# A change to a kernel

A Trainium2 kernel in raw Bass for eight cores. Each change is traced through the code before it is run; then its result is given, and at the end why.

## The inputs

From the reference program:

~~~python
kernel_name = 'mk_sandwich_d1_jaxref_2048_f50f7f'
~~~

The reference program's inputs, by name, type and shape, before any split over the cores:

~~~text
L0_attn_x: float32 [4, 4096, 2048]
L0_attn_wq: float32 [2048, 2048]
L0_attn_wk: float32 [2048, 2048]
L0_attn_wv: float32 [2048, 2048]
L0_attn_wo: float32 [2048, 2048]
L0_attn_fq1_w: float32 [128, 128]
L0_attn_fq1_b: float32 [128]
L0_attn_fq2_w: float32 [128, 128]
L0_attn_fq2_b: float32 [128]
L0_attn_fk1_w: float32 [128, 128]
L0_attn_fk1_b: float32 [128]
L0_attn_fk2_w: float32 [128, 128]
L0_attn_fk2_b: float32 [128]
L0_attn_norm_w: float32 [128]
L0_ffn_pweight: float32 [2048, 2048, 4]
L0_ffn_nweight: float32 [2048, 2048, 4]
L0_ffn_exps: float32 [4]
L0_ffn_bexps: float32 [4]
L0_ffn_mask_weight: float32 [4]
L0_ffn_scale: float32 [1]
L0_ffn_pbias: float32 [2048, 4]
L0_ffn_nbias: float32 [2048, 4]
L0_ffn_biasscale: float32 [1]
~~~

## The kernel

This version passes the check below. Parts that the changes do not touch are left out, as marked.

~~~python
import contextlib
import numpy as np
import ml_dtypes
import concourse.bass as bass
import concourse.mybir as mybir
from concourse.bass_utils import run_bass_kernel_spmd
F32 = mybir.dt.float32
BF16 = mybir.dt.bfloat16
AF = mybir.ActivationFunctionType
OP = mybir.AluOpType
AX = mybir.AxisListType
D = 2048
# ... lines 13 to 15 left out
TB = 4
NIC = 16
# ... lines 18 to 24 left out
T3_AT = {8: 0, 9: 1, 10: 2, 11: 3}
# ... lines 26 to 29 left out
PT_AT = {3: 0, 5: 1, 7: 2, 9: 3}
# ... lines 31 to 75 left out
def ring_plan():
# ... lines 77 to 88 left out
    def stage(name, t, fb):
        if name == "f":
            plan.append(("b", fb, False))
        for ic in range(16):
            plan.append((name, fb * 16 + ic, False))
    for f in range(NFS):
        t, h = f // H, f % H
        g, tb = v_part(f + 64)
# ... lines 97 to 126 left out
def build():
# ... lines 128 to 130 left out
    xo_d = din("xo", [2048, D])
    xp_d = din("xp", [2048, D])
# ... lines 133 to 143 left out
    out_d = nc.dram_tensor("out", [2048, D], F32, kind="ExternalOutput").ap()
    sc_w = {n: nc.dram_tensor("sc_w" + n, [64, 128, 1024], BF16, kind="Internal").ap()
            for n in "kqvof"}
    sc_bias = nc.dram_tensor("sc_bias", [2, D], BF16, kind="Internal").ap()
    sc_x2 = nc.dram_tensor("sc_x2", [2048, D], F32, kind="Internal").ap()
    trimask_d = nc.inline_tensor(np.triu(np.ones((128, 128))).astype(
        ml_dtypes.bfloat16), name="trimask").ap()
    with contextlib.ExitStack() as stack:
        def sbuf(name, shape, dt=F32):
            return stack.enter_context(nc.sbuf_tensor(name, shape, dt))
        def sem(name):
            return stack.enter_context(nc.semaphore(name))
        ln_h = [sbuf("ln_h0", [128, NIC * TILE], BF16), sbuf("ln_h1", [128, NIC * TILE], BF16)]
        ln_l = [sbuf("ln_l0", [128, NIC * TILE], BF16), sbuf("ln_l1", [128, NIC * TILE], BF16)]
        obuf = sbuf("obuf", [128, TB * D])
        abuf = sbuf("abuf", [128, TB * D])
        xs = sbuf("xs", [128, D])
# ... lines 161 to 170 left out
        on = sbuf("on", [128, 512])
# ... lines 172 to 196 left out
        xh = sbuf("xh", [128, D], BF16)
# ... lines 198 to 200 left out
        o_h = obuf[:, 0:4096].bitcast(BF16)
        o_l = obuf[:, 4096:8192].bitcast(BF16)
        xr = [xs[:], vb[:, 0:4096].bitcast(F32), vb[:, 4096:8192].bitcast(F32), st_f[:]]
        def turned(n):
            if n < 4:
                return ln_h[n % 2], ln_l[n % 2], ENDS["k", 16 * n - 17] if n >= 2 else 0
            if n in (4, 5):
                return ln_h[n % 2], ln_l[n % 2], ENDS["k", 16 * n - 17]
            if n in (6, 8, 10):
                t = (n - 6) // 2
                return ln_h[t % 2], ln_l[t % 2], ENDS["q", 64 + 16 * t + 15]
            if n in (7, 9):
                t = (n - 7) // 2
                return ln_h[t % 2], ln_l[t % 2], ENDS["f", t, 3, 0]
            return o_h, o_l, ENDS["o", 3, 3, 0]
        def row4(tb):
            return slice(tb * D, (tb + 1) * D)
        def result_of(name, n, tb):
# ... lines 219 to 221 left out
            return abuf[:, row4(tb)]
# ... lines 223 to 225 left out
        bkp = sc_f
        bpr, bnr, bex = xs[:, 0:64], xs[:, 64:128], xs[:, 128:132]
        b16, b16a, sgn, cnt = (xs[:, 160 + 16 * i:176 + 16 * i] for i in range(4))
        b16hl = [xs[:, 240 + 8 * i:248 + 8 * i].bitcast(BF16) for i in range(2)]
        outb = abuf[:, 6144:7168].bitcast(BF16), abuf[:, 6144:8192].bitcast(BF16)
        def acc_of(j):
            return on[:] if j < JOBS_AT[64, 0][0] else abuf[:, 7168:7680]
        PK = stack.enter_context(nc.psum_tensor("pk", [128, 512], F32))
        PQ = stack.enter_context(nc.psum_tensor("pq", [128, 512], F32))
        PV = stack.enter_context(nc.psum_tensor("pv", [128, 512], F32))
        PF = [stack.enter_context(nc.psum_tensor(f"pf{i}", [128, 512], F32)) for i in range(2)]
        PX = stack.enter_context(nc.psum_tensor("px", [128, 512], F32))
        PO = stack.enter_context(nc.psum_tensor("po", [128, 512], F32))
        PS = stack.enter_context(nc.psum_tensor("ps", [128, 512], F32))
        VP = (PV, PQ, PO, PS)
        WB = ((PK, PS, PX, PO), (PF[0], PF[1], PQ, PV))
        EA, EB = (PQ, PV, PF[0], PK), (PF[1], PX, PS, PO)
        END_BANKS = ((PS, PK, PQ, PV), (PK, PQ, PV, PF[0]), (PK, PF[1], PX, PS),
                     EA, EB, EA, EB, EA) + ((PF[1], PX), (PS, PO)) * 4
        x0h = [vb[:, tb * D:(tb + 1) * D] for tb in range(4)]
        ld_c = sem("ld_c")
        ld_x0 = [sem(f"ld_first{i}") for i in range(4)]
        ld_b = sem("ld_b")
        ld_x = [sem(f"ld_x{i}") for i in range(2)]
        ld_xs = sem("ld_xs")
        ld_xr = [sem(f"ld_xr{i}") for i in range(4)]
# ... lines 252 to 258 stand in the diff
        st_bg = sem("st_bg")
        st_bias = sem("st_bias")
        st_x2 = [sem(f"st_x2_{i}") for i in range(4)]
        st_out = sem("st_out")
        fm_sc = sem("fm_sc")
        fm_hi = sem("fm_hi")
        fm_lo = sem("fm_lo")
        co_sig = sem("co_sig")
        bi_clip = sem("bi_clip")
        bi_act = sem("bi_act")
        bi_val = sem("bi_val")
        ones_ok = sem("ones_ok")
        rg_use = sem("rg_use")
        rg_hi = sem("rg_hi")
        rg_lo = sem("rg_lo")
        bg_sig = sem("bg_sig")
        bg_free = sem("bg_free")
        bg_acc = sem("bg_acc")
        bg_hi = sem("bg_hi")
        bg_lo = sem("bg_lo")
        ln_var = sem("ln_var")
        ln_sd = sem("ln_sd")
        ln_x = sem("ln_x")
        ln_hi = sem("ln_hi")
        ln_lo = sem("ln_lo")
# ... lines 284 to 319 left out
        def stage(u):
            return abuf[:, (u % 3) * 2048:(u % 3 + 1) * 2048]
        def job_stage(u):
            buf = STAGING[u][0]
            return stage(buf) if buf < 3 else obuf[:, (buf - 1) * 2048:buf * 2048]
# ... lines 325 to 332 left out
        def _(sync):
            for tb in range(4):
                sync.dma_start(obuf[:, tb * D:(tb + 1) * D],
                               xp_d[tb * 128:(tb + 1) * 128, :]).then_inc(ld_x0[tb], 16)
            u = 0
            for n, (name, pid, own) in enumerate(PLAN):
# ... lines 339 to 345 left out
                        u += 1
                    continue
                sync.wait_ge(rg_use, n - R + 1)
                if n < len(SELF_BEFORE) + R:
                    sync.wait_ge(st_r[n % R], 16 * kept(n))
                m = STORED.get((name, pid), 0)
                if name in "kv" and n < ENDS["k", 32]:
                    sync.wait_ge(st_r[m % R], 16 * kept(m))
                if name == "q" and n < ENDS["q", 64]:
                    sync.wait_ge(st_bg, 16 * (1 + max(j for j, x in enumerate(JOBS)
                                                      if x[0] == "q")))
                if name == "b":
                    if n < ENDS["f", 0, 0, 0]:
                        sync.wait_ge(st_bias, 32)
                    sync.dma_start(piece(n)[0:2, 0:512], sc_bias[:, pid * 512:(pid + 1) * 512]
                                   ).then_inc(ld_r[n % R], 16)
                    continue
                if name in "of" and n < ENDS[name, 0, 0, 0]:
                    sync.wait_ge(st_bg, 16 * len(JOBS))
                sync.dma_start(piece(n), sc_w[name][pid]).then_inc(ld_r[n % R], 16)
            sync.wait_ge(st_out, 16 * 16)
            for tb in range(4):
                sync.wait_ge(st_x2[tb], 16 * 3)
        @block.gpsimd
        def _(gpsimd):
# ... lines 371 to 377 stand in the diff
                kind, i = JOBS[j]
                for k in range(loads_of(j)):
                    u = LOAD0[j] + k
                    buf, before, _ = STAGING[u]
                    if before >= 0:
                        gpsimd.wait_ge(bg_free, before + 1)
# ... lines 384 to 390 stand in the diff
                    else:
                        gpsimd.dma_start(job_stage(u).rearrange("p (j o) -> p j o", j=4),
                                         w_d[kind][4 * i:4 * i + 4].rearrange("j p o -> p j o")
                                         ).then_inc(ld_bg[buf], 16)
            def store_job(j):
                kind, i = JOBS[j]
                gpsimd.wait_ge(bg_lo, j + 1)
                if kind == "f":
                    gpsimd.dma_start(sc_w["f"][i], outb[0][:, 0:1024]).then_inc(st_bg, 16)
                else:
                    gpsimd.dma_start(
                        sc_w[kind][4 * i:4 * i + 4].rearrange("j p c -> p j c"),
                        outb[1].rearrange("p (j c) -> p j c", j=4)).then_inc(st_bg, 16)
            def load_xs(src, t, tb):
                row = t * TILE + tb * 128
                gpsimd.dma_start(xs[:], src[row:row + 128, :]).then_inc(ld_xs, 16)
            n_self = 0
            def store_pieces(first, last):
                nonlocal n_self
                for n in range(first, last):
                    name, pid, own = PLAN[n]
                    if own:
                        n_self += 1
                        gpsimd.wait_ge(rg_lo, n_self)
                        gpsimd.dma_start(sc_w[name][pid], piece(n)).then_inc(st_r[n % R], 16)
            for dst, src in ((bpr, pbias_d), (bnr, nbias_d), (bex, bexps_d)):
                gpsimd.dma_start(dst, src).then_inc(ld_b, 16)
            load_job(0)
            for s in range(-3, 64):
                t, h = s // H, s % H
                if s < 16:
                    store_pieces(ENDS["vp", s] - 4, ENDS["vp", s])
                if 0 <= s < 16:
                    store_pieces(ENDS["k", s] - 4, ENDS["k", s])
                if s >= 0 and h == 1:
                    load_ahead(t + 1, 0)
                    load_ahead(t + 1, 1)
                if s >= 0 and h in (5, 7):
                    load_ahead(t + 1, h // 2)
                for j in JOBS_AT.get((s, 0), []):
                    if j + 1 < len(JOBS):
                        load_job(j + 1)
                    store_job(j)
                if s == 16:
                    gpsimd.wait_ge(bi_val, 1)
                    for hl in range(2):
                        gpsimd.dma_start(sc_bias[hl].rearrange("(p j) -> p j", j=16),
                                         b16hl[hl]).then_inc(st_bias, 16)
            gpsimd.wait_ge(st_bias, 32)
            n_ln = 20
            for f in range(NFS):
                t, h = f // H, f % H
# ... lines 443 to 449 stand in the diff
                        n = 4 * (t - 1) + tb
                        gpsimd.wait_ge(x2_ok, n + 1)
                        row = (t - 1) * TILE + tb * 128
                        gpsimd.dma_start(sc_x2[row:row + 128, :],
                                         abuf[:, tb * D:(tb + 1) * D]).then_inc(st_x2[tb], 16)
                        if tb < 3:
                            load_xs(xo_d, t - 1, tb + 1)
                    if 1 <= t <= 2 and hs == 11:
                        gpsimd.wait_ge(st_x2[0], 16 * t)
                        load_xs(sc_x2, t - 1, 0)
                    if 1 <= t <= 2 and hs in N4_AT:
                        tb = N4_AT[hs]
                        n = 4 * (t - 1) + tb
                        gpsimd.wait_ge(y_ok, n + 1)
                        row = (t - 1) * TILE + tb * 128
                        gpsimd.dma_start(out_d[row:row + 128, :],
                                         abuf[:, tb * D:(tb + 1) * D]).then_inc(st_out, 16)
                        if tb < 3:
                            gpsimd.wait_ge(st_x2[tb + 1], 16 * t)
                            load_xs(sc_x2, t - 1, tb + 1)
                    if t >= 1 and hs in T3_AT:
                        n_ln += 1
                    if t < 3 and hs == 15:
                        load_xs(xo_d, t + 1, 0)
# ... lines 474 to 480 stand in the diff
                            if j + 1 < len(JOBS):
                                load_job(j + 1)
                            store_job(j)
            for tb in range(4):
                if tb in (1, 2):
                    gpsimd.wait_ge(o_mm, (0, 60, 64)[tb])
                if tb == 3:
                    gpsimd.wait_ge(sta, 128)
                row = 3 * TILE + tb * 128
                gpsimd.dma_start(xr[tb], xo_d[row:row + 128, :]).then_inc(ld_xr[tb], 16)
# ... lines 491 to 497 stand in the diff
                for tb in range(4):
                    gpsimd.wait_ge(y_ok, 4 * n + tb + 1)
                    row = n * TILE + tb * 128
                    gpsimd.dma_start(out_d[row:row + 128, :], result_of("f", n, tb)
                                     ).then_inc(st_out, 16)
        @block.tensor
        def _(tensor):
            rn = 0
            n_map = 0
            n_kv = 0
            copied = 0
            def mm3(out, lT_hi, lT_lo, r_hi, r_lo, start, stop):
                tensor.matmul(out, lT_hi, r_hi, start=start, stop=False)
                tensor.matmul(out, lT_hi, r_lo, start=False, stop=False)
                return tensor.matmul(out, lT_lo, r_hi, start=False, stop=stop)
            def take(name, pid):
                nonlocal rn
                n = rn
                rn += 1
                assert PLAN[n][0:2] == (name, pid)
                if SELF[n]:
                    tensor.wait_ge(rg_lo, self_count(n + 1))
                else:
                    tensor.wait_ge(ld_r[n % R], 16 * landed(n))
                return piece(n)
            def ln_of(t):
                return ln_h[t % 2], ln_l[t % 2]
            def values_part(s):
                g, q = v_part(s)
                lh, ll = ln_of(g // 4)
# ... lines 528 to 534 stand in the diff
                    for tb in range(4):
                        at = slice(ic * TILE + tb * 128, ic * TILE + (tb + 1) * 128)
                        e = mm3(VP[tb][:], lh[:, at], ll[:, at], w[:, 0:512], w[:, 512:1024],
                                ic == 0, ic == 15)
                    e.then_inc(rg_use, 1)
            def projection(bank, w, j, lh, ll):
                for i in range(4):
                    ic = 4 * j + i
                    at = slice(ic * TILE, (ic + 1) * TILE)
                    e = mm3(bank[:], w[:, i * 256:i * 256 + 128], w[:, i * 256 + 128:i * 256 + 256],
                            lh[:, at], ll[:, at], ic == 0, ic == 15)
                e.then_inc(rg_use, 1)
            def map_early(g):
                nonlocal n_map
                tensor.wait_ge(ks_lo, g + 1)
                tensor.wait_ge(fm_x, n_map)
                for c in range(4):
                    at = slice(c * 128, (c + 1) * 128)
                    e = mm3(PF[c // 2][:, (c % 2) * 256:(c % 2 + 1) * 256],
                            k_h[:, at], k_l[:, at], fmw_h[:, 256:512], fmw_l[:, 256:512],
                            c % 2 == 0, c % 2 == 1)
                e.then_inc(fm_mm, 1)
                n_map += 1
            def state_early(g):
                nonlocal n_kv
                vg = g // 4
                tensor.wait_ge(kts_lo, g + 1)
                tensor.wait_ge(vp_lo, 4 * (vg + 1))
                tensor.wait_ge(sta, g)
                vh, vl = vb_h[vg % 2], vb_l[vg % 2]
# ... lines 565 to 593 left out
            def stage_matmuls(name, n, fb, tbs, banks):
                nonlocal copied
                ah, al = (o_h, o_l) if name == "o" or n == 3 else ln_of(n)
                if name == "f":
                    bias = take("b", fb)[0:2, 0:512]
                    for i in range(len(tbs)):
                        e = tensor.matmul(banks[i][:], ones2[:], bias, start=True, stop=False)
                    e.then_inc(rg_use, 1)
                for ic in range(16):
                    w = take(name, fb * 16 + ic)
                    if name == "o" and fb == 0 and ic in (0, 15):
                        tensor.wait_ge(ld_o[ic % 2], 32 * (8 * n + 8))
                    for i, tb in enumerate(tbs):
                        at = slice(ic * TILE + tb * 128, ic * TILE + (tb + 1) * 128)
                        e = mm3(banks[i][:], ah[:, at], al[:, at], w[:, 0:512],
                                w[:, 512:1024], ic == 0 and name == "o", ic == 15)
                    e.then_inc(rg_use, 1)
                copied += len(tbs)
            def stages(f):
                for (name, n, fb, tbs) in STAGES_AT.get(f, []):
                    if fb == 0:
                        tensor.wait_ge(ks_lo, 65 + f)
                        tensor.wait_ge(sc_m, f - 1)
                        tensor.wait_ge(sta, n_kv)
                        tensor.wait_ge(o_n, f - 1)
                    elif fb == 1:
                        tensor.wait_ge(fm_x, n_map)
                        tensor.wait_ge(qs_lo, 1 + f)
                        tensor.wait_ge(vf_lo, f)
# ... lines 623 to 629 stand in the diff
                if f == 0:
                    state_early(63)
                if 1 <= f <= NFS:
                    tensor.wait_ge(qs_lo, f)
                    feature_map(1, q_h, q_l)
                if 2 <= f <= NFS + 1:
                    i = f - 2
                    g = 64 + i
                    vh, vl = vb_h[g // 4 % 2], vb_l[g // 4 % 2]
                    tensor.wait_ge(sc_lo, i + 1)
                    tensor.wait_ge(sts_lo, i + 1)
                    tensor.wait_ge(o_n, i)
                    for j in range(4):
                        at = slice(j * 128, (j + 1) * 128)
                        col = slice(j * 512 + (g % 4) * 128, j * 512 + (g % 4 + 1) * 128)
                        mm3(PO[:, at], qp_h[:, at], qp_l[:, at], sc_h[:, at], sc_l[:, at],
                            j == 0, False)
                        e = mm3(PO[:, at], sm_h[:, at], sm_l[:, at], vh[:, col], vl[:, col],
                                False, j == 3)
                    e.then_inc(o_mm, 1)
            def rest(f):
                nonlocal n_kv
                if f < NFS:
                    tensor.wait_ge(ks_lo, 64 + f + 1)
                    feature_map(0, k_h, k_l)
                if 1 <= f <= NFS:
                    i = f - 1
                    g = 64 + i
                    vg = g // 4
# ... lines 659 to 671 left out
                    tensor.wait_ge(sta, 64 + i)
                    if vg > 16:
                        tensor.wait_ge(vf_lo, 4 * (vg - 16))
                    vh, vl = vb_h[vg % 2], vb_l[vg % 2]
                    for j in range(4):
                        at = slice(j * 128, (j + 1) * 128)
                        col = slice(j * 512 + (g % 4) * 128, j * 512 + (g % 4 + 1) * 128)
                        e = mm3(PX[:, at], kt_h[:, at], kt_l[:, at], vh[:, col], vl[:, col],
                                j == 0, j == 3)
                    e.then_inc(kv_mm, 1)
                    n_kv += 1
            for f in range(NFS):
                t, h = f // H, f % H
                vg, vtb = v_part(f + 64)
                has_v = 1 <= f <= 60
                lh, ll = ln_of(t)
                vlh, vll = ln_of(vg // 4)
                def values(ic):
                    w = take("v", (vg % 4) * 16 + ic)
                    at = slice(ic * TILE + vtb * 128, ic * TILE + (vtb + 1) * 128)
                    mm3(PV[:], vlh[:, at], vll[:, at], w[:, 0:512], w[:, 512:1024],
                        ic == 0, ic == 15).then_inc(rg_use, 1)
                tensor.wait_ge(ks_lo, 64 + f)
                if has_v:
                    if f == 1:
                        tensor.wait_ge(vp_lo, 68)
# ... lines 698 to 704 stand in the diff
                        values(2 * j)
                        values(2 * j + 1)
                middle(f)
                if f == 0:
                    tensor.wait_ge(vp_lo, 68)
                tensor.wait_ge(qs_lo, f)
                for j in range(4):
                    if has_v:
                        values(8 + 2 * j)
                        values(9 + 2 * j)
                    projection(PQ, take("q", h * 4 + j), j, lh, ll)
                stages(f)
                if copied > 0:
                    tensor.wait_ge(wt_ev, copied)
                rest(f)
            e_banks = iter(zip(END_STAGES, END_BANKS))
            def next_stage():
                (name, n, fb, tbs), banks = next(e_banks)
                stage_matmuls(name, n, fb, tbs, banks)
            middle(64)
            tensor.wait_ge(ks_lo, 128)
# ... lines 726 to 732 stand in the diff
            tensor.wait_ge(fm_x, n_map)
            next_stage()
            middle(65)
            tensor.wait_ge(wt_ev, COPIED["f", 2, 1, 0])
            tensor.wait_ge(sta, n_kv)
            tensor.wait_ge(sc_m, 64)
            next_stage()
            rest(65)
            tensor.wait_ge(wt_ev, COPIED["f", 2, 2, 0])
            next_stage()
            tensor.wait_ge(wt_ev, COPIED["f", 2, 2, 3])
            tensor.wait_ge(o_n, 64)
            next_stage()
            for fb in range(2):
                tensor.wait_ge(wt_ev, COPIED["o", 3, fb, 3])
                next_stage()
            tensor.wait_ge(wt_ev, COPIED["o", 3, 2, 3])
            next_stage()
            before = [COPIED["o", 3, 3, 3]] * 2 + [COPIED["f", 3, fb, pair + 1]
                                                   for pair in (0, 2) for fb in range(4)]
# ... lines 753 to 759 stand in the diff
            n_ln = 0
            n_turn = 0
            n_root = 0
            n_self = 0
            n_sig = 0
            for dst, src in ((trimask[:], trimask_d), (fmb[:], fb_d),
                             (kqf[:], fm_d), (bkp[:], pb_d), (nw_sb[:], normw_d),
                             (cc[:], coef_d)):
                scalar.dma_start(dst, src).then_inc(ld_c, 16)
            def root():
                nonlocal n_root
                n_root += 1
# ... lines 772 to 797 stand in the diff
                name = PLAN[n][0]
                src = stage(u)[:, (n_self % 4) * 512:(n_self % 4 + 1) * 512]
                if n_self % 4 == 0:
                    scalar.wait_ge(ld_st[u % 3], 16 * (u // 3 + 1))
                if n >= R:
                    scalar.wait_ge(rg_use, n - R + 1)
                    scalar.wait_ge(st_r[n % R], 16 * kept(n - R))
                if name == "k":
                    scalar.copy(piece(n).rearrange("p (i hl o) -> p i hl o", i=4, hl=2)[:, :, 0, :],
                                src.rearrange("p (i o) -> p i o", i=4)).then_inc(rg_hi, 1)
                else:
                    scalar.copy(piece(n)[:, 0:512], src).then_inc(rg_hi, 1)
                n_self += 1
            def job_start(j):
                nonlocal n_sig
                kind, i = JOBS[j]
                u = LOAD0[j]
                if kind == "f":
                    for k in range(2):
                        scalar.wait_ge(ld_bg[STAGING[u + k][0]], 16 * STAGING[u + k][2])
                        scalar.activation(job_stage(u + k), job_stage(u + k), AF.Sigmoid,
                                          bias=0.0, scale=1.0).then_inc(bg_sig, 1)
                    n_sig += 2
                    return
                scalar.wait_ge(ld_bg[STAGING[u][0]], 16 * STAGING[u][2])
                if j > 0:
                    scalar.wait_ge(st_bg, 16 * j)
                if kind == "q":
                    scalar.copy(outb[1].rearrange("p (g hl o) -> p g hl o", g=16, hl=2)[:, :, 0, :],
# ... lines 827 to 830 left out
                        job_stage(u).rearrange("p (g o) -> p g o", g=4), AF.Copy, bias=0.0,
                        scale=nw_sb[:, 0:1]).then_inc(bg_hi, 1)
            def job_finish(j):
                if JOBS[j][0] == "f":
                    nf = sum(1 for x in JOBS[:j + 1] if x[0] == "f")
                    scalar.wait_ge(bg_acc, nf)
                    scalar.wait_ge(st_bg, 16 * j)
                    scalar.copy(outb[0][:, 0:512], acc_of(j)).then_inc(bg_hi, 1)
            def jobs_at(s, half):
                js = JOBS_AT.get((s, half), [])
                for j in js:
                    job_start(j)
                    if j != js[-1]:
                        job_finish(j)
            def jobs_end(s, half):
                js = JOBS_AT.get((s, half), [])
                if js:
                    job_finish(js[-1])
            def map_first(i, q):
                scalar.wait_ge(fm_mm, i + 1)
                scalar.wait_ge(fm_x, i)
                scalar.activation(f1b[:], PF[0][:], AF.Identity, bias=fmb[:, 2 - 2 * q:3 - 2 * q],
                                  scale=1.0).then_inc(fm_b, 1)
            for tb in range(5):
                if tb < 4:
# ... lines 856 to 862 stand in the diff
            scalar.wait_ge(fm_sc, 1)
            scalar.copy(fmw_h[:], kqf[:]).then_inc(fm_hi, 1)
            for s in range(-3, NPS + 1):
                t, h = s // H, s % H
                g, q = v_part(s)
                if 0 <= s < 16:
# ... lines 869 to 875 stand in the diff
                        scalar.wait_ge(kv_mm, 4 * g - 4)
                    for tb in range(4):
                        scalar.copy(vb_h[g % 2][:, tb * 512:(tb + 1) * 512], VP[tb][:]
                                    ).then_inc(vp_hi, 1)
                if s >= 1:
                    scalar.wait_ge(fm_x, s)
                    if s >= 2:
                        scalar.wait_ge(kv_mm, s - 1)
                    scalar.copy(kt_h[:], kqf[:]).then_inc(kts_hi, 1)
                if s < 12:
                    for n in range(ENDS["vp", s + 1] - 4, ENDS["vp", s + 1]):
                        piece_high(n)
                if 0 <= s < NPS:
                    if s == 15:
                        scalar.activation(cc[:, 0:4], cc[:, 0:4], AF.Sigmoid, bias=0.0, scale=1.0
                                          ).then_inc(co_sig, 1)
                        scalar.wait_ge(bi_clip, 1)
                        scalar.activation(sgn, b16, AF.Sign, bias=0.0, scale=1.0)
                        scalar.activation(b16a, b16, AF.Abs, bias=0.0, scale=15.0
                                          ).then_inc(bi_act, 1)
                    jobs_at(s, 0)
                if 0 <= s < NPS:
                    scalar.wait_ge(rg_use, ENDS["k", s])
                    scalar.copy(k_h[:], PK[:]).then_inc(ks_hi, 1)
                    jobs_end(s, 0)
                    if h in P1_AT:
                        root()
                        norm_high(obuf[:, row4(P1_AT[h] % 2)])
            def token_roots(t, hs):
                if t >= 1 and hs in N2_AT:
                    root()
                if t >= 1 and hs in N3_AT:
                    root()
                    norm_high(abuf[:, row4(N3_AT[hs])])
                if 1 <= t <= 2 and hs in N4_AT:
                    root()
                if t < 3 and hs in N1_AT:
                    root()
# ... lines 914 to 922 stand in the diff
                    scalar.copy(result_of(name, n, tb)[:, fb * 512:(fb + 1) * 512],
                                banks[i][:]).then_inc(wt_ev, 1)
            def middle(f):
                if 1 <= f <= NFS:
                    i = f - 1
                    map_first(map_index(i, 1), 1)
                    scalar.wait_ge(fm_x, map_index(i, 1) + 1)
                if 2 <= f <= NFS + 1:
                    i = f - 2
                    scalar.wait_ge(o_mm, i + 1)
                    scalar.wait_ge(sc_lo, i + 1)
                    scalar.activation(on[:], PO[:], AF.Square, bias=0.0, scale=1.0
                                      ).then_inc(o_sq, 1)
                if 1 <= f <= NFS:
                    if f > 1:
                        scalar.wait_ge(o_mm, f - 1)
                    scalar.copy(qp_h[:], kqf[:]).then_inc(qps_hi, 1)
                if 2 <= f <= NFS + 1:
                    scalar.wait_ge(o_var, f - 1)
                    scalar.activation(gn_r[:], gn_r[:], AF.Sqrt, bias=0.0, scale=1.0
                                      ).then_inc(o_sd, 1)
            def rest(f):
                if 2 <= f <= NFS + 1:
                    scalar.wait_ge(o_n, f - 1)
                    if f > 2:
                        scalar.wait_ge(ld_o[(f - 3) % 2], 32 * ((f - 3) // 2 + 1))
                    scalar.copy(on_h[:], on[:]).then_inc(os_hi, 1)
                if f < NFS:
# ... lines 951 to 956 left out
                    scalar.copy(kp_h[:], kqf[:]).then_inc(kps_hi, 1)
                if 1 <= f <= NFS:
# ... lines 959 to 962 left out
                    scalar.copy(sc_h[:], sc_f[:]).then_inc(sts_hi, 1)
                    scalar.wait_ge(sc_m, i + 1)
                    scalar.copy(sm_h[:], on[:]).then_inc(sc_hi, 1)
                if f < NFS:
                    scalar.wait_ge(kps_lo, f + 1)
                    scalar.wait_ge(kv_mm, 64 + f)
                    for dst, src in ((kt_h, kp_h), (kt_l, kp_l)):
                        scalar.dma_start_transpose(dst.rearrange("p (j d) -> p j d", j=4), src[:]
                                                   ).then_inc(ld_kt, 16)
                if 2 <= f <= NFS + 1:
# ... lines 973 to 975 left out
                    for dst, src in ((o_h, on_h), (o_l, on_l)):
                        scalar.dma_start_transpose(
                            dst[:, at].rearrange("p (j c) -> p j c", j=4), src[:]
                        ).then_inc(ld_o[i % 2], 16)
            for f in range(NFS):
                t, h = f // H, f % H
                vg, vtb = v_part(f + 64)
# ... lines 983 to 986 left out
                scalar.wait_ge(rg_use, ENDS["k", 64 + f] - (2 if 1 <= f <= 60 else 0))
                scalar.copy(k_h[:], PK[:]).then_inc(ks_hi, 1)
# ... lines 989 to 995 left out
                if 1 <= f <= 60:
                    scalar.wait_ge(rg_use, ENDS["vf", f] - 1)
                    i = 4 * vg - 5 - 64
                    if i >= 0:
                        scalar.wait_ge(o_mm, i + 1)
                    else:
                        scalar.wait_ge(kv_mm, 4 * vg - 4)
                    scalar.copy(vb_h[vg % 2][:, vtb * 512:(vtb + 1) * 512], PV[:]
                                ).then_inc(vf_hi, 1)
                scalar.wait_ge(rg_use, ENDS["q", 64 + f])
                scalar.copy(q_h[:], PQ[:]).then_inc(qs_hi, 1)
                if f < 16:
                    jobs_end(64 + f, 1)
                for (name, n, fb, tbs) in STAGES_AT.get(f, []):
                    if name == "o" and fb == 0:
                        if n == 0:
                            scalar.wait_ge(st_bg, 16 * len(JOBS))
                        else:
                            scalar.wait_ge(st_out, 64 * n)
                    copies(name, n, fb, tbs, WB[fb % 2])
                rest(f)
            middle(64)
            copies(*END_STAGES[0], END_BANKS[0])
            rest(64)
            copies(*END_STAGES[1], END_BANKS[1])
            middle(65)
            copies(*END_STAGES[2], END_BANKS[2])
            rest(65)
            for k in range(3, 7):
                copies(*END_STAGES[k], END_BANKS[k])
            for tb in range(5):
# ... lines 1027 to 1033 stand in the diff
            copies(*END_STAGES[7], END_BANKS[7])
            for _ in range(4):
                root()
            for k in range(8, 16):
                copies(*END_STAGES[k], END_BANKS[k])
                if k in (11, 15):
                    root()
                    root()
        @block.vector
        def _(vector):
            n_ln = 0
            n_root = 0
            n_self = 0
            n_sig = 0
            n_xs = 0
            vector.memset(st_f[:], 0.0)
            vector.memset(ones2[:], 1.0)
            vector.drain().then_inc(ones_ok, 1)
            def low(dst, bank, hi):
                return vector.scalar_tensor_tensor(dst, bank, 1.0, hi, OP.mult, OP.subtract)
            def statistics(src):
                nonlocal n_root
                n_root += 1
                for j in range(4):
                    vector.bn_stats(mv[:, j * 6:(j + 1) * 6], src[:, j * 512:(j + 1) * 512])
                vector.drain()
# ... lines 1060 to 1066 left out
            def normalise(blk):
                return vector.tensor_scalar(blk, blk, stat[:, 0:1], rstd[:, 0:1],
                                            OP.subtract, OP.mult)
            def norm_low(blk, hi):
                nonlocal n_ln
                n_ln += 1
                vector.wait_ge(ln_hi, n_ln)
                vector.tensor_tensor(blk.bitcast(BF16)[:, 0:D], blk, hi, OP.subtract
                                     ).then_inc(ln_lo, 1)
            def piece_low(n):
                nonlocal n_self
                src = stage(n_self // 4)[:, (n_self % 4) * 512:(n_self % 4 + 1) * 512]
                n_self += 1
                vector.wait_ge(rg_hi, n_self)
                if PLAN[n][0] == "k":
                    p4 = piece(n).rearrange("p (i hl o) -> p i hl o", i=4, hl=2)
                    vector.tensor_tensor(p4[:, :, 1, :], src.rearrange("p (i o) -> p i o", i=4),
                                         p4[:, :, 0, :], OP.subtract).then_inc(rg_lo, 1)
                else:
                    vector.tensor_tensor(piece(n)[:, 512:1024], src, piece(n)[:, 0:512],
                                         OP.subtract).then_inc(rg_lo, 1)
            def job_start(j):
# ... lines 1089 to 1091 left out
                if kind == "f":
                    acc = acc_of(j)
                    vector.drain()
                    for k in range(2):
                        n_sig += 1
                        vector.wait_ge(bg_sig, n_sig)
                        for n in range(4):
                            src = job_stage(u + k)[:, n * 512:(n + 1) * 512]
                            if k == 0 and n == 0:
                                vector.tensor_scalar(acc, src, cc[:, 0:1], None, OP.mult)
                            else:
                                vector.scalar_tensor_tensor(
                                    acc, src, (cc, ncc)[k][:, n:n + 1], acc, OP.mult, OP.add)
# ... lines 1105 to 1171 left out
            for tb in range(5):
                if tb < 4:
                    blk = obuf[:, tb * D:(tb + 1) * D]
                    vector.wait_ge(ld_x0[tb], 16)
                    statistics(blk)
                    normalise(blk)
                    vector.drain().then_inc(ln_x, 1)
                if tb > 0:
                    norm_low(obuf[:, row4(tb - 1)], x0h[tb - 1])
# ... lines 1181 to 1194 left out
            for s in range(-3, NPS + 1):
# ... lines 1196 to 1200 left out
                if 0 <= s < NPS and h in PT_AT:
                    norm_low(obuf[:, row4(PT_AT[h] % 2)], xh[:])
# ... lines 1203 to 1228 left out
                if 0 <= s < NPS:
# ... lines 1230 to 1234 left out
                    if h in P1_AT:
                        tb = P1_AT[h]
                        blk = obuf[:, (tb % 2) * D:(tb % 2 + 1) * D]
                        vector.wait_ge(ld_x[tb % 2], 16 * (2 * t + tb // 2 + 1))
                        statistics(blk)
                        normalise(blk)
# ... lines 1241 to 1261 left out
            def add_norm(name, n, tb, other, dst):
                blk = result_of(name, n, tb)
                finish_statistics(mv_of(name, n, tb))
                normalise(blk)
                vector.drain()
                return vector.tensor_tensor(dst, other, blk, OP.add)
            def token_norms(t, hs):
                if t >= 1 and hs in N2_AT:
                    tb = N2_AT[hs]
                    next_xs()
                    add_norm("o", t - 1, tb, xs[:], abuf[:, row4(tb)])
                    vector.drain().then_inc(x2_ok, 1)
                if t >= 1 and hs in N3_AT:
                    tb = N3_AT[hs]
                    blk = abuf[:, row4(tb)]
                    statistics(blk)
                    vector.wait_ge(st_x2[tb], 16 * t)
                    normalise(blk)
                    vector.drain().then_inc(ln_x, 1)
                if 1 <= t <= 2 and hs in N4_AT:
                    tb = N4_AT[hs]
                    next_xs()
                    add_norm("f", t - 1, tb, xs[:], abuf[:, row4(tb)])
                    vector.drain().then_inc(y_ok, 1)
                if t < 3 and hs in N1_AT:
                    next_xs()
                    statistics(xs)
                    normalise(xs[:])
                    vector.drain().then_inc(ln_x, 1)
            def window(t, hs):
                if t >= 1 and hs in T3_AT:
                    norm_low(abuf[:, row4(T3_AT[hs])], xh[:])
                if t < 3 and hs in T1_AT:
                    norm_low(xs[:], xh[:])
# ... lines 1296 to 1369 left out
            for f in range(NFS):
                t, h = f // H, f % H
                vg, vtb = v_part(f + 64)
# ... lines 1373 to 1385 left out
                if 1 <= f <= 60:
                    at = slice(vtb * 512, (vtb + 1) * 512)
                    vector.wait_ge(vf_hi, f)
                    low(vb_l[vg % 2][:, at], PV[:], vb_h[vg % 2][:, at]).then_inc(vf_lo, 1)
# ... lines 1390 to 1405 left out
            for tb in range(4):
                blk = abuf[:, row4(tb)]
                vector.wait_ge(ld_xr[tb], 16)
                add_norm("o", 3, tb, xr[tb], blk)
                vector.drain().then_inc(x2_ok, 1)
                if tb > 0:
                    norm_low(xr[tb - 1], xh[:])
                statistics(blk)
                vector.tensor_scalar(xr[tb], blk, stat[:, 0:1], rstd[:, 0:1],
                                     OP.subtract, OP.mult)
                vector.drain().then_inc(ln_x, 1)
            norm_low(xr[3], xh[:])
            gather(*END_STAGES[7])
            for tb in range(4):
                vector.wait_ge(ld_xr[tb], 32)
                add_norm("f", 2, tb, xr[tb], result_of("f", 2, tb))
                vector.drain().then_inc(y_ok, 1)
            for k in range(8, 16):
                gather(*END_STAGES[k])
                if k in (11, 15):
                    for tb in END_STAGES[k][3]:
                        add_norm("f", 3, tb, abuf[:, row4(tb)], result_of("f", 3, tb))
# ... lines 1428 to 1438 left out
def kernel(**inputs):
# ... lines 1440 to 1442 left out
    zeros = np.zeros((2048, D), np.float32)
# ... lines 1444 to 1473 left out
    out = np.empty((4, 4096, D), np.float32)
# ... lines 1475 to 1478 left out
~~~

## The check

Each version is built for the chip and then run in the instruction-level simulator with its race detector on. The run must end, and the outputs must be finite and agree with the reference within bounds. A version can fail by a data race, a semaphore race, a deadlock, NaN or inf, wrong values, a read of memory that it has not written, or a refusal by the build. The simulator fills memory that was never written with NaN and refuses most reads of bytes that still belong to an earlier tile.

## Change 1, to the kernel above

~~~diff
--- before.py
+++ after.py
@@ -252,7 +252,8 @@
         ld_st = [sem(f"ld_st{i}") for i in range(3)]
         ld_r = [sem(f"ld_r{i}") for i in range(R)]
         ld_bg = [sem(f"ld_bg{i}") for i in range(5)]
-        ld_ln = sem("ld_ln")
+        ld_lnh = sem("ld_lnh")
+        ld_lnl = sem("ld_lnl")
         ld_kt = sem("ld_kt")
         ld_o = [sem(f"ld_o{i}") for i in range(2)]
         st_r = [sem(f"st_r{i}") for i in range(R)]
@@ -371,7 +372,7 @@
             def load_ahead(t, tb):
                 src = xp_d if t < 4 else xo_d
                 row = (t % 4) * TILE + tb * 128
-                gpsimd.wait_ge(ld_ln, 32 * max(4, 4 * (t - 1) + 3 + tb))
+                gpsimd.wait_ge(ld_lnl, 16 * max(4, 4 * (t - 1) + 3 + tb))
                 gpsimd.dma_start(obuf[:, (tb % 2) * D:(tb % 2 + 1) * D],
                                  src[row:row + 128, :]).then_inc(ld_x[tb % 2], 16)
             def load_job(j):
@@ -384,7 +385,7 @@
                     elif buf < 3:
                         gpsimd.wait_ge(rg_lo, 128)
                     else:
-                        gpsimd.wait_ge(ld_ln, 32 * 4)
+                        gpsimd.wait_ge(ld_lnl, 16 * 4)
                     if kind == "f":
                         gpsimd.dma_start(job_stage(u), (pw_d, nw_d)[k][i]
                                          ).then_inc(ld_bg[buf], 16)
@@ -443,7 +444,7 @@
                 for half in range(2):
                     hs = 2 * h + half
                     if t >= 1 and hs == 5:
-                        gpsimd.wait_ge(ld_ln, 32 * n_ln)
+                        gpsimd.wait_ge(ld_lnl, 16 * n_ln)
                         load_xs(xo_d, t - 1, 0)
                     if t >= 1 and hs in N2_AT:
                         tb = N2_AT[hs]
@@ -474,7 +475,7 @@
                     if t < 3 and hs in T1_AT:
                         n_ln += 1
                         if T1_AT[hs] < 3:
-                            gpsimd.wait_ge(ld_ln, 32 * n_ln)
+                            gpsimd.wait_ge(ld_lnl, 16 * n_ln)
                             load_xs(xo_d, t + 1, T1_AT[hs] + 1)
                     if f < 16:
                         for j in JOBS_AT.get((64 + f, half), []):
@@ -491,7 +492,7 @@
             for tb in range(4):
                 gpsimd.wait_ge(x2_ok, 13 + tb)
                 gpsimd.wait_ge(st_x2[tb], 16 * 3)
-                gpsimd.wait_ge(ld_ln, 32 * (45 + tb))
+                gpsimd.wait_ge(ld_lnl, 16 * (45 + tb))
                 row = 2 * TILE + tb * 128
                 gpsimd.dma_start(xr[tb], sc_x2[row:row + 128, :]).then_inc(ld_xr[tb], 16)
             for n in range(2, 4):
@@ -528,7 +529,8 @@
                 if q == 0:
                     tensor.wait_ge(vp_lo, 4 * g)
                 if q == 0 and g % 4 == 0:
-                    tensor.wait_ge(ld_ln, 32 * 4 * (g // 4 + 1))
+                    tensor.wait_ge(ld_lnh, 16 * 4 * (g // 4 + 1))
+                    tensor.wait_ge(ld_lnl, 16 * 4 * (g // 4 + 1))
                 for j in range(4):
                     ic = 4 * q + j
                     w = take("v", (g % 4) * 16 + ic)
@@ -623,7 +625,8 @@
                     else:
                         tensor.wait_ge(wt_ev, COPIED[name, n, fb - 2, 3])
                     if name == "f" and fb == 0:
-                        tensor.wait_ge(ld_ln, 32 * (28 + 8 * n))
+                        tensor.wait_ge(ld_lnh, 16 * (28 + 8 * n))
+                        tensor.wait_ge(ld_lnl, 16 * (28 + 8 * n))
                         tensor.wait_ge(ones_ok, 1)
                     stage_matmuls(name, n, fb, tbs, WB[fb % 2])
             def middle(f):
@@ -698,7 +701,8 @@
                     else:
                         tensor.wait_ge(vf_lo, f - 1)
                     if vg % 4 == 0 and vtb == 0:
-                        tensor.wait_ge(ld_ln, 32 * (20, 24, 32, 40)[vg // 4 - 4])
+                        tensor.wait_ge(ld_lnh, 16 * (20, 24, 32, 40)[vg // 4 - 4])
+                        tensor.wait_ge(ld_lnl, 16 * (20, 24, 32, 40)[vg // 4 - 4])
                 for j in range(4):
                     projection(PK, take("k", h * 4 + j), j, lh, ll)
                     if has_v:
@@ -726,7 +730,8 @@
             tensor.wait_ge(qs_lo, 64)
             tensor.wait_ge(vf_lo, 60)
             tensor.wait_ge(sc_m, 63)
-            tensor.wait_ge(ld_ln, 32 * 44)
+            tensor.wait_ge(ld_lnh, 16 * 44)
+            tensor.wait_ge(ld_lnl, 16 * 44)
             next_stage()
             rest(64)
             tensor.wait_ge(wt_ev, COPIED["f", 2, 0, 3])
@@ -753,7 +758,8 @@
             for k in range(8):
                 tensor.wait_ge(wt_ev, before[k])
                 if k % 4 == 0:
-                    tensor.wait_ge(ld_ln, 32 * (46 + k // 2))
+                    tensor.wait_ge(ld_lnh, 16 * (46 + k // 2))
+                    tensor.wait_ge(ld_lnl, 16 * (46 + k // 2))
                 next_stage()
         @block.scalar
         def _(scalar):
@@ -772,26 +778,31 @@
                 scalar.wait_ge(ln_var, n_root)
                 scalar.activation(rstd[:], rstd[:], AF.Sqrt, bias=0.0, scale=1.0
                                   ).then_inc(ln_sd, 1)
+            def turned_part(n, tb, l):
+                used = turned(n)[2]
+                if used > 0:
+                    scalar.wait_ge(rg_use, used)
+                return turned(n)[l].rearrange("p (ic c) -> p ic c", ic=NIC)[
+                    :, :, tb * 128:(tb + 1) * 128]
             def norm_high(blk):
                 nonlocal n_ln
                 n_ln += 1
+                src = x0h[n_ln - 1] if n_ln <= 4 else xh[:]
                 scalar.wait_ge(ln_x, n_ln)
                 if n_ln > 4:
-                    scalar.wait_ge(ld_ln, 32 * (n_ln - 1))
-                scalar.copy(x0h[n_ln - 1] if n_ln <= 4 else xh[:], blk).then_inc(ln_hi, 1)
-            def turn(blk):
+                    scalar.wait_ge(ld_lnh, 16 * (n_ln - 1))
+                scalar.copy(src, blk).then_inc(ln_hi, 1)
+                dst = turned_part((n_ln - 1) // 4, (n_ln - 1) % 4, 0)
+                scalar.wait_ge(ln_hi, n_ln)
+                scalar.dma_start_transpose(dst, src).then_inc(ld_lnh, 16)
+            def turn_low(blk):
                 nonlocal n_turn
-                n, tb = n_turn // 4, n_turn % 4
                 n_turn += 1
-                dst_h, dst_l, used = turned(n)
+                dst = turned_part((n_turn - 1) // 4, (n_turn - 1) % 4, 1)
                 scalar.wait_ge(ln_lo, n_turn)
-                if used > 0:
-                    scalar.wait_ge(rg_use, used)
-                hi = x0h[tb] if n == 0 else xh[:]
-                for dst, src in ((dst_h, hi), (dst_l, blk.bitcast(BF16)[:, 0:D])):
-                    scalar.dma_start_transpose(
-                        dst.rearrange("p (ic c) -> p ic c", ic=NIC)[:, :, tb * 128:(tb + 1) * 128],
-                        src).then_inc(ld_ln, 16)
+                if n_turn > 4:
+                    scalar.wait_ge(ld_lnl, 16 * (n_turn - 1))
+                scalar.dma_start_transpose(dst, blk.bitcast(BF16)[:, 0:D]).then_inc(ld_lnl, 16)
             def piece_high(n):
                 nonlocal n_self
                 u = n_self // 4
@@ -856,7 +867,7 @@
                     root()
                     norm_high(obuf[:, row4(tb)])
                 if tb > 0:
-                    turn(obuf[:, row4(tb - 1)])
+                    turn_low(obuf[:, row4(tb - 1)])
             own = [n for n in range(len(SELF_BEFORE) - 1) if SELF[n]]
             for n in own[0:4]:
                 piece_high(n)
@@ -869,7 +880,7 @@
                     for n in range(ENDS["k", s] - 4, ENDS["k", s]):
                         piece_high(n)
                 if 0 <= s < NPS and h in PT_AT:
-                    turn(obuf[:, row4(PT_AT[h] % 2)])
+                    turn_low(obuf[:, row4(PT_AT[h] % 2)])
                 if q == 3:
                     scalar.wait_ge(rg_use, ENDS["vp", s])
                     if g >= 2:
@@ -914,9 +925,9 @@
                     norm_high(xs[:])
             def window(t, hs):
                 if t >= 1 and hs in T3_AT:
-                    turn(abuf[:, row4(T3_AT[hs])])
+                    turn_low(abuf[:, row4(T3_AT[hs])])
                 if t < 3 and hs in T1_AT:
-                    turn(xs[:])
+                    turn_low(xs[:])
             def copies(name, n, fb, tbs, banks):
                 scalar.wait_ge(rg_use, ENDS[name, n, fb, tbs[0]])
                 for i, tb in enumerate(tbs):
@@ -1027,7 +1038,7 @@
                 if tb < 4:
                     root()
                 if tb > 0:
-                    turn(xr[tb - 1])
+                    turn_low(xr[tb - 1])
                 if tb < 4:
                     root()
                     norm_high(xr[tb])
~~~

### Trace

1. The hunks in order.
 - Declarations: `ld_ln` becomes `ld_lnh` and `ld_lnl`, one more semaphore.
 - `load_ahead`, `load_job`, hs 5, T1, and the last `xr` reload: `32*k` on `ld_ln` becomes `16*k` on `ld_lnl`.
 - Tensor (`values_part`, `stages`, the values loop, the end, the last eight stages): each wait becomes a pair at `16*k`.
 - Scalar: new `turned_part`; `norm_high` now issues the high transpose; `turn_low` issues only the low one.
 - Four call sites of `turn` renamed, including the initial and final loops.

2. Counts. The old code added 32 per 128-row block, 16 for each half. The new code adds 16 per block to each semaphore. The pairs translate exactly: `32 * (28 + 8 * n)` at n=0 was 28 blocks, now 448 on each. Blocks 1-4 are the start, 5-20 the prefix (n=1..4), 21-24 n=5, 25-28 n=6, 29-32 n=7, up to 45-48 n=11. The constants (20, 24, 32, 40), 44 and 46 + k//2 fit this.

3. Could partial increments of several DMAs meet a threshold early? The Trainium skill's DMA page warns that two DMAs sharing a semaphore can fill each other's count. For blocks 1-4 four may be in flight, but the smallest wait on either semaphore is 64, which needs all four. From block 5, `scalar.wait_ge(ld_lnh, 16 * (n_ln - 1))` precedes issue n_ln, and `scalar.wait_ge(ld_lnl, 16 * (n_turn - 1))` precedes low issue n_turn. At block 5 both are 64; at block 30 both are 464; at block 48 both are 752. Only one DMA per semaphore is ever outstanding past 64, so every threshold has one meaning.

4. Does the high transpose read finished bytes? `scalar.copy(src, blk).then_inc(ln_hi, 1)` is followed by `scalar.wait_ge(ln_hi, n_ln)` and then the DMA. Only this copy is shown incrementing `ln_hi`, so n_ln means this copy is complete. Source and destination shapes are the old ones: [128, 2048] BF16 into [128, 16, 128].

5. Overwrite of `xh`. The copy for block n must follow the high DMA n-1 and also the vector read of `xh` in `norm_low` n-1. The DMA is covered by the `ld_lnh` wait. The vector read was formerly covered by `ld_ln` at 32*(n-1), since the low transpose came after `ln_lo`; `ld_lnh` does not imply that. Is it open? The old `norm_high(n)` for n > 4 waited for transposes that only the scalar stream's own `turn(n-1)` issues, so in the passing code `turn(n-1)` stands earlier in the scalar program. The new `turn_low` stands at the same call sites and holds `scalar.wait_ge(ln_lo, n_turn)`. The sites agree where printed: the prefix has `PT_AT` before the norm at the end of step s, and the final loop has `turn_low(xr[tb - 1])` before `norm_high(xr[tb])`. Hence scalar has observed `ln_lo` >= n-1 before copying block n. The initial loop does run `norm_high(tb)` before `turn_low(tb-1)`, but there the four `x0h` slices are distinct. Block 5 comes after `turn_low` of block 4. This closes.

6. Destination reuse. The high half is now written earlier, before `ln_lo`. `turned_part` still waits `rg_use` at `used`, the same bound for both halves. Matmuls reading ln_h and ln_l of the old contents are covered equally by that bound, so moving the high write after the same bound opens nothing. For n=2 the bound is ENDS["k",15]; `values_part` for tile 0 ends earlier in the tensor stream. For n=11 the destination is `o_h` after ENDS["o",3,3,0], and `xr` does not lie in obuf.

7. Could the earlier `rg_use` wait deadlock scalar?
 - n=2..4: the norm at step s >= 16(n-1) comes after `scalar.wait_ge(rg_use, ENDS["k", s])`, already beyond ENDS["k",16n-17].
 - n=5: f >= 0, after all prefix k steps.
 - n=6, 8, 10: bounds ENDS["q",79], 95, 111; scalar waited for these at f=15, 31, 47, before t=1, 2, 3.
 - n=7, 9: bound ENDS["f",0,3,0] and ENDS["f",1,3,0]. `N1_AT` and `STAGES_AT` values are left out. However, N4 normalises the same "f" results at t=1, 2 and reads `xs`, which gpsimd reloads for N1 at hs 15 after its N4 loads; the N4 root needs statistics of results that scalar's `copies` produce, and `copies` waits `ENDS[name, n, fb, tbs[0]]`. So those copies precede the N1 norm in the scalar stream.
 - n=11: `copies` of END_STAGES[3..6] precede the final loop, and these are the four "o" stages by the tensor code's COPIED names.
 No new wait depends on a later scalar instruction.

8. Gpsimd waits that dropped the high half. They guard obuf, xs, xr, or job staging. High DMAs read only `x0h` or `xh`, never those. The low DMA of block n follows `ln_lo` n, which follows `ln_hi` n, so `ld_lnl` at 16n also covers the scalar copy reading `blk` and the vector's in-place subtract. `load_ahead` uses 4(t-1)+3+tb: for t=2, tb=2 that is 9, the block 2·4+0+1 that held obuf slot 0. Correct.

9. `x0h` lies in vb, which scalar later fills from VP. `values_part` at g=0 waits for both semaphores at 64 before the matmuls whose end releases those copies, so all four high reads are over.

10. Transpose streams. The DMA page's corruption rule concerns transposes on different queues; all printed ones (`ld_lnh`, `ld_lnl`, `ld_kt`, `ld_o`) are issued from scalar, one stream, as before.

11. Tensor pairs. Every consumer of ln_h and ln_l that held one `ld_ln` wait now holds both. Abuf rows used by T3 are overwritten by copies only after the "f" stage, gated by the pair at 28+8n. A leftover `ld_ln` name in unprinted lines cannot be seen and is not assumed.

12. Weighing. The riskiest new access is the scalar copy into `xh` against the vector's read of it; `scalar.wait_ge(ln_lo, n_turn)` in the preceding `turn_low` closes it. The earlier `rg_use` waits at n=7 and 9 are second and follow from the N4 order. Nothing found remains open, so the forecast is a pass.

Verdict before the run: it passes the check (chance of passing: 88 in 100).

### Result

The version passed the check. It also gave the right result on a Trainium2 chip.

## Why change 1 passed

A near version failed with a semaphore race:

~~~text
SemaphoreRace: Activation (I-37594) increments semaphore 130:ld_lnl from 80 to 96 and is not ordered after Pool (I-5409)'s wait for it >= 80, which can be met by Activation (I-37512) (incremented it to 80) and also by this update: on hardware the wait may pass after either.
~~~

From that version to this one:

~~~diff
--- before.py
+++ after.py
@@ -801,4 +801,6 @@
                 dst = turned_part((n_turn - 1) // 4, (n_turn - 1) % 4, 1)
                 scalar.wait_ge(ln_lo, n_turn)
+                if n_turn > 4:
+                    scalar.wait_ge(ld_lnl, 16 * (n_turn - 1))
                 scalar.dma_start_transpose(dst, blk.bitcast(BF16)[:, 0:D]).then_inc(ld_lnl, 16)
             def piece_high(n):
~~~

The easiest place to break is the low half's count. From block 5 on, the single `ld_ln` wait before each high copy had also held block n's transposes back until block n-1's had landed. After the split, `norm_high` waits on `ld_lnh` only, so nothing there bounds `ld_lnl`.

`turn_low` supplies its own bound: `scalar.wait_ge(ld_lnl, 16 * (n_turn - 1))`. The near version lacks that line. Its message names the Activation increment from 80 to 96, block 6, which is not ordered after Pool's wait for >= 80. Of the printed Pool waits only the one in `load_ahead(1, 2)` asks for 80: 4·0 + 3 + 2 = 5 blocks, 16·5 = 80, before the reload of `obuf` slot 0, which block 5's low transpose reads. With the line, block 6's transpose is issued only after 80 is reached, so only block 5's count can meet the wait.

The deciding rule follows from the message and the added line: an increment that a `>=` wait does not count but that could also meet it must be ordered after that wait or after the increments that the wait counts. The Trainium skill's DMA page gives the hardware ground: two DMAs in flight on one semaphore can fill each other's count. Harm on a chip from the near version is not run.

Blocks 1 to 4 may overlap, since the smallest wait is 64 and needs all four.

The trace in hindsight. The forecast was right. Step 3 decided it: it cites the `ld_lnl` wait, recounts 64, 464 and 752 correctly, and concludes that one DMA per semaphore is outstanding past 64. Step 12 ranks `xh` reuse first, while the near version failed on the count that step 3 closes.

Step 1 is false in "Four call sites of `turn` renamed": there are five, one in the initial loop, one under `PT_AT`, one each under `T3_AT` and `T1_AT`, one in the final loop. Step 8 is false in "never those": `x0h` and `xr[1]`, `xr[2]` are the same bytes of `vb`. This does no harm, since only blocks 1 to 4 read `x0h`, and scalar waits for 64 on `ld_lnh` before block 5.

Step 7 for n=7 and 9 rests on the left-out `N1_AT`, `N4_AT` and `STAGES_AT`, and step 11 partly on left-out lines of `result_of`. The pass settles both doubts for the simulator, and the correct chip run agrees.

To carry over. When one DMA semaphore is split in two, check that, wherever another engine waits for an intermediate count, the next DMA on each new semaphore is still issued after a wait for the previous DMA's full count, or is ordered after that engine's wait.
